# Moving the tail of the first FFN layer into the first mixing pass, and rearranging the hand-over from the mixing passes to the second FFN layer

A Trainium2 kernel in raw Bass, reviewed for correctness before it was run.

## The reference

~~~python
import numpy as np
import jax
import jax.numpy as jnp
def _softmax(x, axis=-1):
    return jax.nn.softmax(x, axis=axis)
def _gelu(x):
    return jax.nn.gelu(x, approximate=True)
def _silu(x):
    return jax.nn.silu(x)
def _sigmoid(x):
    return jax.nn.sigmoid(x)
def _layernorm(x, axis=-1, eps=1e-05):
    m = jnp.mean(x, axis=axis, keepdims=True)
    v = jnp.var(x, axis=axis, keepdims=True)
    return (x - m) / jnp.sqrt(v + eps)
def _scatter_add(tgt, idx, src, axis=0):
    return tgt.at[idx].add(src)
def _segment_sum(src, seg, n):
    return jax.ops.segment_sum(src, seg, n)
kernel_name = 'mk_macaron_d1_jaxref_r8_c68d62'
def setup_inputs(seed: int=0):
    np.random.seed(seed)
    _w = jnp.asarray
    def _L0_attn_setup():
        import jax, jax.numpy as jnp
        import numpy as np
        SHIFTS = (-32, -16, -4, -1, 1, 4, 16, 32)
        LN_EPS = 1e-05
        key = jax.random.key(seed)
        k_x, k_g, k_v, k_gm, k_bt = jax.random.split(key, 5)
        B, L, D = (4, 512, 128)
        n = len(SHIFTS) + 1
        scale = 1.0 / np.sqrt(D)
        x = jax.random.normal(k_x, (B, L, D), dtype=jnp.float32)
        gate_W = jax.random.normal(k_g, (n * D, D), dtype=jnp.float32) * scale
        value_W = jax.random.normal(k_v, (D, D), dtype=jnp.float32) * scale
        gamma = jnp.ones((D,), dtype=jnp.float32)
        beta = jnp.zeros((D,), dtype=jnp.float32)
        return {'x': x, 'gate_W': gate_W, 'value_W': value_W, 'gamma': gamma, 'beta': beta}
    _L0_attn_in = _L0_attn_setup()
    def _L0_ffn_setup():
        import jax, jax.numpy as jnp
        import numpy as np
        HIDDEN = 128
        NUM_EXPERTS = 8
        TOP_K = 2
        key = jax.random.key(seed)
        k_x, k_r, k_w1, k_w2 = jax.random.split(key, 4)
        x = jax.random.normal(k_x, (4, 256, HIDDEN), dtype=jnp.float32)
        router_w = jax.random.normal(k_r, (NUM_EXPERTS, HIDDEN), dtype=jnp.float32) * HIDDEN ** (-0.5)
        w1 = jax.random.normal(k_w1, (NUM_EXPERTS, HIDDEN, 2 * HIDDEN), dtype=jnp.float32) * HIDDEN ** (-0.5)
        w2 = jax.random.normal(k_w2, (NUM_EXPERTS, 2 * HIDDEN, HIDDEN), dtype=jnp.float32) * (2 * HIDDEN) ** (-0.5)
        return {'x': x, 'router_w': router_w, 'w1': w1, 'w2': w2}
    _L0_ffn_in = _L0_ffn_setup()
    _d = {'L0_attn_x': _L0_attn_in['x'], 'L0_attn_gate_W': _L0_attn_in['gate_W'], 'L0_attn_value_W': _L0_attn_in['value_W'], 'L0_attn_gamma': _L0_attn_in['gamma'], 'L0_attn_beta': _L0_attn_in['beta'], 'L0_ffn_router_w': _L0_ffn_in['router_w'], 'L0_ffn_w1': _L0_ffn_in['w1'], 'L0_ffn_w2': _L0_ffn_in['w2']}
    _x0 = _d['L0_attn_x']
    _d['L0_attn_x'] = jax.random.normal(jax.random.fold_in(jax.random.key(seed), 1), (4, 1024, 128), dtype=_x0.dtype)
    del _x0
    return _d
def reference(L0_attn_x, L0_attn_gate_W, L0_attn_value_W, L0_attn_gamma, L0_attn_beta, L0_ffn_router_w, L0_ffn_w1, L0_ffn_w2):
    def _L0_attn_ref(x, gate_W, value_W, gamma, beta):
        import jax, jax.numpy as jnp
        import numpy as np
        SHIFTS = (-32, -16, -4, -1, 1, 4, 16, 32)
        LN_EPS = 1e-05
        B, L, D = x.shape
        n = len(SHIFTS) + 1
        v = jnp.einsum('bld,ed->ble', x, value_W)
        stacked = jnp.stack([v] + [jnp.roll(v, -s, axis=1) for s in SHIFTS], axis=2)
        gates = jax.nn.sigmoid(jnp.einsum('bld,ed->ble', x, gate_W))
        gates = gates.reshape(B, L, n, D)
        out = jnp.sum(stacked * gates, axis=2)
        mu = jnp.mean(out, axis=-1, keepdims=True)
        var = jnp.mean(jnp.square(out - mu), axis=-1, keepdims=True)
        return (out - mu) * jax.lax.rsqrt(var + LN_EPS) * gamma + beta
    def _L0_ffn_ref(x, router_w, w1, w2):
        import jax, jax.numpy as jnp
        import numpy as np
        HIDDEN = 128
        NUM_EXPERTS = 8
        TOP_K = 2
        bsz, seq, hidden = x.shape
        tokens = x.reshape(-1, hidden)
        logits = tokens @ router_w.T
        topk_vals, topk_idx = jax.lax.top_k(logits, TOP_K)
        weights = jax.nn.softmax(topk_vals, axis=-1)
        h = jnp.einsum('td,edf->etf', tokens, w1)
        h = jax.nn.gelu(h, approximate=False)
        out_all = jnp.einsum('etf,efd->etd', h, w2)
        out_ted = jnp.transpose(out_all, (1, 0, 2))
        gathered = jnp.take_along_axis(out_ted, topk_idx[:, :, None], axis=1)
        output = jnp.sum(weights[:, :, None] * gathered, axis=1)
        return output.reshape(bsz, seq, hidden)
    x = L0_attn_x
    x = x + 0.5 * _L0_ffn_ref(_layernorm(x, axis=-1), L0_ffn_router_w, L0_ffn_w1, L0_ffn_w2)
    x = x + _L0_attn_ref(_layernorm(x, axis=-1), L0_attn_gate_W, L0_attn_value_W, L0_attn_gamma, L0_attn_beta)
    x = x + 0.5 * _L0_ffn_ref(_layernorm(x, axis=-1), L0_ffn_router_w, L0_ffn_w1, L0_ffn_w2)
    return x
_drawn_inputs = setup_inputs
def setup_inputs(seed=0):
    import zlib
    import numpy as np
    out = dict(_drawn_inputs(seed))
    spreads = {'L0_attn_gamma': (1.0, 0.2), 'L0_attn_beta': (0.0, 0.1)}
    factors = {}
    for name, (base, spread) in spreads.items():
        noise = np.random.default_rng([zlib.crc32(name.encode()), seed]).standard_normal(out[name].shape)
        drawn = base * np.exp(spread * noise) if base else spread * noise
        out[name] = jnp.asarray(drawn.astype(out[name].dtype))
    for name, factor in factors.items():
        out[name] = (out[name] * factor).astype(out[name].dtype)
    return out
~~~

## The kernel before

This version passed the check below.

~~~python
from contextlib import ExitStack
import concourse.bass as bass
from concourse import mybir
F32 = mybir.dt.float32
F32R = mybir.dt.float32r
ALU = mybir.AluOpType
ACT = mybir.ActivationFunctionType
AX_X = mybir.AxisListType.X
P = 128
SHIFTS = (0, -32, -16, -4, -1, 1, 4, 16, 32)
LN_EPS = 1e-05
BELOW_ALL = -3.0e38
def macaron_program(nc, x_in, gate_W, value_W, gamma, beta, router_w, w1, w2, out):
    BATCH, SEQ, D = x_in.shape
    E, _, FF = w1.shape
    T = BATCH * SEQ
    BLK = 512
    TPB = BLK // P
    NB = T // BLK
    BPS = SEQ // BLK
    FH = FF // P
    NS = len(SHIFTS)
    U = NS + 1
    HALO = max(SHIFTS)
    LAG = 3
    HB = 4
    TPS = SEQ // P
    assert D == P and FH == 2 and BPS == 2 and E % HB == 0 and LAG < HB and E == 8
    MIXW_ROUNDS = (range(0, 4), range(4, 8), range(8, U))
    MIXW_STEPS = (0, 1, 4)
    POOL_UNITS = (2, 5, 8)
    DVE_UNITS = tuple(u for u in range(1, U) if u not in POOL_UNITS)
    NPU, NDU = len(POOL_UNITS), len(DVE_UNITS)
    x_tiles = x_in.rearrange("b s d -> (b s) d").rearrange("(n p) d -> p n d", p=P)
    out_tiles = out.rearrange("b s d -> (b s) d").rearrange("(n p) d -> p n d", p=P)
    def zero(n):
        return isinstance(n, int) and n == 0
    with ExitStack() as ctx:
        def sb(name, shape, dt=F32):
            return ctx.enter_context(nc.sbuf_tensor(name, shape, dt))
        def psum(name, shape):
            return ctx.enter_context(nc.psum_tensor(name, shape, F32))
        def sem(name):
            return ctx.enter_context(nc.semaphore(name))
        x_res = sb("x_res", [P, NB * TPB, D])
        xT_hi = sb("xT_hi", [P, NB, BLK], F32R)
        xT_lo = sb("xT_lo", [P, NB, BLK], F32R)
        w1_hi = sb("w1_hi", [P, E, FF], F32R)
        w1_lo = sb("w1_lo", [P, E, FF], F32R)
        w2_hi = sb("w2_hi", [P, E, FH, D], F32R)
        w2_lo = sb("w2_lo", [P, E, FH, D], F32R)
        mix_hi = sb("mix_hi", [P, U, P], F32R)
        mix_lo = sb("mix_lo", [P, U, P], F32R)
        rt_hi = sb("rt_hi", [P, E], F32R)
        rt_lo = sb("rt_lo", [P, E], F32R)
        gelu_h = sb("gelu_h", [P, 2, FH, BLK])
        scaled_h = sb("scaled_h", [P, HB, FH, BLK])
        h_hi = sb("h_hi", [P, HB, FH, BLK], F32R)
        h_lo = sb("h_lo", [P, HB, FH, BLK], F32R)
        pool_mix = sb("pool_mix", [P, 2, SEQ])
        v_pad = sb("v_pad", [P, 2, SEQ + 2 * HALO])
        mixed = sb("mixed", [P, SEQ])
        z_mix = sb("z_mix", [P, TPS, D])
        xn_ffn = sb("xn_ffn", [P, TPB, D])
        xn_mix = sb("xn_mix", [P, TPB, D])
        yT = sb("yT", [P, BLK])
        lgT = sb("lgT", [P, BLK])
        wT = sb("wT", [P, 2, BLK], F32R)
        sel = sb("sel", [P, E, P], F32R)
        sel_raw = sb("sel_raw", [P, E, P])
        rt_raw = sb("rt_raw", [E, D])
        ident = sb("ident", [P, P])
        gamma_b = sb("gamma_b", [P, D])
        beta_b = sb("beta_b", [P, D])
        stats = sb("stats", [P, 2, TPB, 6])
        mv = sb("mv", [P, 2, TPB, 2])
        veps = sb("veps", [P, 2, TPB])
        rstd = sb("rstd", [P, 2, TPB])
        stats_o = sb("stats_o", [P, TPS, 6])
        mv_o = sb("mv_o", [P, TPS, 2])
        veps_o = sb("veps_o", [P, TPS])
        rstd_o = sb("rstd_o", [P, TPS])
        nbias_o = sb("nbias_o", [P, TPS])
        m_half = sb("m_half", [P, TPS])
        eps_c = sb("eps_c", [P, TPS])
        wait_pad = sb("wait_pad", [P, 1])
        rank = sb("rank", [P, TPB, E])
        top = sb("top", [P, 8, TPB])
        pick = sb("pick", [P, 6, TPB, E])
        w16 = sb("w16", [P, TPB, 2 * E])
        ps_up = psum("ps_up", [P, 2, FH, BLK])
        ps_out = psum("ps_out", [P, 2, BLK])
        ps_t = psum("ps_t", [P, TPB, P])
        ps_r = psum("ps_r", [P, BLK])
        ps_y, ps_w = ps_out[:, 0, :], ps_out[:, 1, :]
        logits = ps_r[:, :].rearrange("p (t c) -> p t c", c=P)[:, :, 0:E]
        w1_raw = scaled_h[:, 0:2, :, :].rearrange("p a k c -> p (a k c)").rearrange("p (e f) -> p e f", e=E)
        w2_raw = scaled_h[:, 2:4, :, :].rearrange("p a k c -> p (a k c)").rearrange("p (e k d) -> p e k d", e=E, k=FH)
        mix_raw = pool_mix[:, :, :].rearrange("p a c -> p (a c)")[:, 0:U * D].rearrange("p (u d) -> p u d", u=U)
        acc_d, prod_d = gelu_h[:, 0, :, :].rearrange("p k c -> p (k c)"), gelu_h[:, 1, :, :].rearrange("p k c -> p (k c)")
        acc_p, prod_p = pool_mix[:, 0, :], pool_mix[:, 1, :]
        s_x0, s_x1, s_w1, s_w2, s_rt, s_mixw, s_gb = (sem(n) for n in ("x0_in", "x1_in", "w1_in", "w2_in", "rt_in", "mixw_in", "gb_in"))
        s_zero, s_const = sem("consts_cleared"), sem("consts_ready")
        s_sel, s_rank, s_pad = sem("sel_ready"), sem("rank_ready"), sem("rows_cleared")
        s_rtT, s_rts = sem("router_turned"), sem("router_split")
        s_w1h, s_w1l, s_w2h, s_w2l = (sem(n) for n in ("w1_hi_ready", "w1_lo_ready", "w2_hi_ready", "w2_lo_ready"))
        s_mixT, s_mixh, s_mixl = sem("mixw_turned"), sem("mixw_hi_ready"), sem("mixw_lo_ready")
        class Norm:
            def __init__(self, n):
                self.link, self.stat, self.veps, self.rstd, self.xn, self.turned, self.split = (
                    sem(f"{n}_{k}") for k in ("link", "stats_ready", "veps_ready", "rstd_ready", "xn_ready", "turned", "split"))
        nf, nm = Norm("ffn"), Norm("mix")
        s_lg, s_lgT, s_lgt = sem("logitsT_ready"), sem("logitsT_copied"), sem("logits_ready")
        s_tl, s_gap, s_tanh, s_w16, s_wt, s_wT = (sem(n) for n in ("top_link", "gap_ready", "tanh_ready", "w16_ready", "wT_turned", "wT_ready"))
        s_up, s_bc, s_gelu, s_scaled, s_hi, s_lo, s_down = (
            sem(n) for n in ("up_done", "weights_spread", "gelu_done", "scaled_done", "h_hi_done", "h_lo_done", "down_done"))
        s_yT, s_yt, s_xnew = sem("yT_copied"), sem("y_turned"), sem("x_updated")
        s_mm, s_v, s_gate, s_dg, s_pg, s_dl, s_pl = (
            sem(n) for n in ("mix_product_done", "value_copied", "gate_ready", "dve_gate_used", "pool_gate_used", "dve_mix_link", "pool_mix_link"))
        s_psum_p, s_mixed, s_ot, s_ol, s_ostat, s_oveps, s_orstd, s_nb, s_z, s_zg, s_xb, s_xmix = (
            sem(n) for n in ("pool_sum_ready", "mixed_ready", "mixed_turned", "out_link", "out_stats_ready", "out_veps_ready",
                             "out_rstd_ready", "out_bias_ready", "z_ready", "z_gamma_ready", "x_beta_ready", "x_mixed"))
        s_out = sem("out_stored")
        def xblk(b):
            return x_res[:, bass.ds(b * TPB, TPB), :]
        block = ctx.enter_context(nc.Block())
        @block.sync
        def _(sp):
            sp.dma_start(x_res[:, 0:TPB, :], x_tiles[:, 0:TPB, :]).then_inc(s_x0, 16)
            sp.dma_start(w1_raw, w1.rearrange("e d f -> d e f")).then_inc(s_w1, 16)
            sp.dma_start(rt_raw[:], router_w).then_inc(s_rt, 16)
            sp.dma_start(w2_raw, w2.rearrange("e (k p) d -> p e k d", p=P)).then_inc(s_w2, 16)
            sp.dma_start(mix_raw[:, 0:1, :], value_W.rearrange("(u e) d -> e u d", e=P)).then_inc(s_mixw, 16)
            sp.dma_start(mix_raw[:, 1:U, :], gate_W.rearrange("(u e) d -> e u d", e=P)).then_inc(s_mixw, 16)
            sp.dma_start(x_res[:, TPB:, :], x_tiles[:, TPB:, :]).then_inc(s_x1, 16)
            sp.dma_start(gamma_b[:], gamma.rearrange("(a d) -> a d", a=1).partition_broadcast(P)).then_inc(s_gb, 16)
            sp.dma_start(beta_b[:], beta.rearrange("(a d) -> a d", a=1).partition_broadcast(P)).then_inc(s_gb, 16)
            with sp.Fori(0, NB) as b:
                sp.wait_ge(s_xnew, b + NB + 1)
                sp.dma_start(out_tiles[:, bass.ds(b * TPB, TPB), :], xblk(b)).then_inc(s_out, 16)
            sp.wait_ge(s_out, 16 * NB)
        @block.tensor
        def _(pe):
            def turn_x(s, xn, n, free):
                pe.wait_ge(s.xn, n + 1)
                for sm, v in free:
                    pe.wait_ge(sm, v)
                for j in range(TPB):
                    t = pe.transpose(ps_t[:, j, :], xn[:, j, :], ident[:])
                t.then_inc(s.turned, 1)
            def router(b, n):
                pe.wait_ge(nf.split, 2 * n + 2)
                if not zero(n):
                    pe.wait_ge(s_wT, n)
                pe.matmul(ps_r[0:E, :], rt_hi[:], xT_hi[:, bass.ds(b, 1), :], start=True, stop=False)
                pe.matmul(ps_r[0:E, :], rt_hi[:], xT_lo[:, bass.ds(b, 1), :], start=False, stop=False)
                pe.matmul(ps_r[0:E, :], rt_lo[:], xT_hi[:, bass.ds(b, 1), :], start=False, stop=True).then_inc(s_lg, 1)
            def turn_logits(n):
                pe.wait_ge(s_lgT, n + 1)
                for j in range(TPB):
                    t = pe.transpose(ps_r[:, j * P:(j + 1) * P], lgT[:, j * P:(j + 1) * P], ident[:])
                t.then_inc(s_lgt, 1)
            def turn_weights(n):
                pe.wait_ge(s_w16, n + 1)
                for j in range(TPB):
                    t = pe.transpose(ps_r[0:2 * E, j * P:(j + 1) * P], w16[:, j, :], ident[:])
                t.then_inc(s_wt, 1)
            def up(b, e, g, warm):
                if warm:
                    pe.wait_ge(s_gelu, g - 1)
                for k in range(FH):
                    w = slice(k * P, (k + 1) * P)
                    pe.matmul(ps_up[:, e % 2, k, :], w1_hi[:, e, w], xT_hi[:, bass.ds(b, 1), :], start=True, stop=False)
                    pe.matmul(ps_up[:, e % 2, k, :], w1_hi[:, e, w], xT_lo[:, bass.ds(b, 1), :], start=False, stop=False)
                    t = pe.matmul(ps_up[:, e % 2, k, :], w1_lo[:, e, w], xT_hi[:, bass.ds(b, 1), :], start=False, stop=True)
                t.then_inc(s_up, 1)
            def spread(e, g, n, par):
                if e == 0:
                    pe.wait_ge(s_wT, n + 1)
                if not zero(g):
                    pe.wait_ge(s_scaled, g)
                pe.matmul(ps_w, sel[:, e, :], wT[:, bass.ds(par, 1), :], start=True, stop=True).then_inc(s_bc, 1)
            def down(e, g, n):
                pe.wait_ge(s_hi, g + 1)
                pe.wait_ge(s_lo, g + 1)
                if e == 0 and not zero(n):
                    pe.wait_ge(s_yT, n)
                for k in range(FH):
                    pe.matmul(ps_y, w2_hi[:, e, k, :], h_hi[:, e % HB, k, :], start=(e == 0 and k == 0), stop=False)
                    pe.matmul(ps_y, w2_lo[:, e, k, :], h_hi[:, e % HB, k, :], start=False, stop=False)
                    t = pe.matmul(ps_y, w2_hi[:, e, k, :], h_lo[:, e % HB, k, :], start=False, stop=(e == E - 1 and k == FH - 1))
                t.then_inc(s_down, 1)
            def turn_y(n, free):
                pe.wait_ge(s_yT, n + 1)
                for sm, v in free:
                    pe.wait_ge(sm, v)
                for j in range(TPB):
                    t = pe.transpose(ps_t[:, j, :], yT[:, j * P:(j + 1) * P], ident[:])
                t.then_inc(s_yt, 1)
            def ffn_block(layer, b, first, last, second=False):
                n = layer * NB + b
                cold = first and layer == 0
                for e in range(E):
                    g = n * E + e
                    if first and e == 0:
                        pe.wait_ge(nf.split, 2 * n + 2)
                    if cold and e % 2 == 0:
                        pe.wait_ge(s_w1l, e // 2 + 1)
                    up(b, e, g, not (cold and e < 2))
                    if cold and e == 0:
                        turn_weights(0)
                    if cold and e in MIXW_STEPS:
                        turn_mix_weights(MIXW_STEPS.index(e))
                    if e == 4 and not last:
                        turn_logits(n + 1)
                    if e >= LAG:
                        if cold and (e - LAG) % 2 == 0:
                            pe.wait_ge(s_w2l, (e - LAG) // 2 + 1)
                        down(e - LAG, g - LAG, n)
                    elif not first:
                        down(e - LAG + E, g - LAG, n - 1)
                    if e == 2 and not last:
                        if cold:
                            free = [(s_mixl, 2)]
                        elif second and layer == 0:
                            free = [(s_mixl, 3)]
                        elif first or second:
                            free = []
                        else:
                            free = [(nm.split, 2 * b - 2)] if layer == 0 else [(s_xnew, n - 1)]
                        turn_x(nf, xn_ffn, n + 1, free)
                    if e == 3 and not first:
                        if not last:
                            free = [(nf.split, 2 * n + 4)]
                        else:
                            free = [(nm.split, 2 * b - 2)] if layer == 0 else [(s_xnew, n - 1)]
                        turn_y(n - 1, free)
                    if e == 3 and not last:
                        router(b + 1, n + 1)
                    if e == 6 and layer == 0 and not first:
                        turn_x(nm, xn_mix, b - 1, [(s_xnew, b)])
                    spread(e, g, n, b % 2)
                    if e == 7 and not last:
                        turn_weights(n + 1)
            def ffn_layer(layer):
                ffn_block(layer, 0, True, False)
                if layer == 0:
                    ffn_block(layer, 1, False, False, second=True)
                with pe.Fori(2 - layer, NB - 1) as b:
                    ffn_block(layer, b, False, False)
                ffn_block(layer, NB - 1, False, True)
                n = layer * NB + NB - 1
                for e in range(E - LAG, E):
                    down(e, n * E + e, n)
                turn_y(n, [(nm.split, 2 * NB - 2)] if layer == 0 else [(s_xnew, n)])
                if layer == 0:
                    turn_x(nm, xn_mix, NB - 1, [(s_xnew, NB)])
            def turn_mix_weights(r):
                if r == 0:
                    pe.wait_ge(s_mixw, 32)
                elif r == 1:
                    pe.wait_ge(s_mixl, 1)
                else:
                    pe.wait_ge(nf.split, 4)
                for k, u in enumerate(MIXW_ROUNDS[r]):
                    t = pe.transpose(ps_t[:, k, :], mix_raw[:, u, :], ident[:])
                t.then_inc(s_mixT, 1)
            def turn_mixed(i):
                pe.wait_ge(s_mixed, i + 1)
                if not zero(i):
                    pe.wait_ge(s_z, i)
                for j in range(TPS):
                    t = pe.transpose(ps_out[:, j // TPB, (j % TPB) * P:(j % TPB + 1) * P], mixed[:, j * P:(j + 1) * P], ident[:])
                t.then_inc(s_ot, 1)
            def mix_seq(i, first, last=False):
                for u in range(U):
                    if last and u == 5:
                        turn_x(nf, xn_ffn, NB, [(nm.split, 2 * NB)])
                    if last and u == 7:
                        router(0, NB)
                    if last and u == 9:
                        turn_logits(NB)
                    q = i * U + u
                    if not (first and u < 2):
                        if u == 0:
                            pe.wait_ge(s_gate, i * NS - 1)
                        elif u == 1:
                            pe.wait_ge(s_gate, i * NS)
                        elif u == 2:
                            pe.wait_ge(s_v, i + 1)
                        else:
                            pe.wait_ge(s_gate, i * NS + u - 2)
                    for k in range(BPS):
                        if u == 0:
                            pe.wait_ge(nm.split, 4 * i + 2 * k + 2)
                        xb = bass.ds(i * BPS + k, 1)
                        pe.matmul(ps_up[:, u % 2, k, :], mix_hi[:, u, :], xT_hi[:, xb, :], start=True, stop=False)
                        pe.matmul(ps_up[:, u % 2, k, :], mix_hi[:, u, :], xT_lo[:, xb, :], start=False, stop=False)
                        t = pe.matmul(ps_up[:, u % 2, k, :], mix_lo[:, u, :], xT_hi[:, xb, :], start=False, stop=True)
                    t.then_inc(s_mm, 1)
                    if u == 4 and not first:
                        turn_mixed(i - 1)
            pe.wait_ge(s_const, 1)
            pe.wait_ge(s_rt, 16)
            pe.transpose(ps_t[:, 0, 0:E], rt_raw[:], ident[0:E, 0:E]).then_inc(s_rtT, 1)
            turn_x(nf, xn_ffn, 0, [(s_rts, 2)])
            router(0, 0)
            turn_logits(0)
            pe.wait_ge(s_sel, 1)
            ffn_layer(0)
            mix_seq(0, True)
            with pe.Fori(1, BATCH - 1) as i:
                mix_seq(i, False)
            mix_seq(BATCH - 1, False, last=True)
            turn_weights(NB)
            turn_mixed(BATCH - 1)
            pe.wait_ge(s_z, BATCH)
            ffn_layer(1)
        @block.scalar
        def _(act):
            def logits_copy(n):
                if zero(n):
                    act.wait_ge(s_pad, 2)
                act.wait_ge(s_lg, n + 1)
                act.activation(lgT[0:E, :], ps_r[0:E, :], ACT.Copy).then_inc(s_lgT, 1)
            def gap_tanh(n):
                act.wait_ge(s_gap, n + 1)
                act.activation(top[:, 5, :], top[:, 4, :], ACT.Tanh, scale=0.5).then_inc(s_tanh, 1)
            def norm_round(s, b, n):
                act.wait_ge(s.turned, n + 1)
                act.activation(xT_hi[:, bass.ds(b, 1), :], ps_t[:], ACT.Copy).then_inc(s.split, 1)
            def weights_copy(n, par):
                act.wait_ge(s_wt, n + 1)
                act.activation(wT[0:2 * E, bass.ds(par, 1), :], ps_r[0:2 * E, :], ACT.Copy).then_inc(s_wT, 1)
            def gelu(e, g, warm):
                act.wait_ge(s_up, g + 1)
                if warm:
                    act.wait_ge(s_scaled, g - 1)
                act.activation(gelu_h[:, e % 2, :, :], ps_up[:, e % 2, :, :], ACT.Gelu).then_inc(s_gelu, 1)
            def h_round(e, g, warm):
                act.wait_ge(s_scaled, g + 1)
                if warm:
                    act.wait_ge(s_down, g - HB + 1)
                act.activation(h_hi[:, e % HB, :, :], scaled_h[:, e % HB, :, :], ACT.Copy).then_inc(s_hi, 1)
            def y_copy(n):
                act.wait_ge(s_down, (n + 1) * E)
                if not zero(n):
                    act.wait_ge(s_yt, n)
                act.activation(yT[:], ps_y, ACT.Copy).then_inc(s_yT, 1)
            def ffn_block(layer, b, first, last):
                n = layer * NB + b
                cold = first and layer == 0
                for e in range(E):
                    g = n * E + e
                    if e == 0 and not first:
                        weights_copy(n, b % 2)
                    if e == 3 and not last:
                        norm_round(nf, b + 1, n + 1)
                    if e == LAG and not first:
                        y_copy(n - 1)
                    if e == 4 and not last:
                        logits_copy(n + 1)
                    if e == 7 and layer == 0 and not first:
                        norm_round(nm, b - 1, b - 1)
                    if cold and e - 1 in MIXW_STEPS:
                        mix_weights_round(MIXW_STEPS.index(e - 1))
                    gelu(e, g, not (cold and e < 2))
                    if cold and e == 0:
                        weights_copy(0, 0)
                    if e == 6 and not last:
                        gap_tanh(n + 1)
                    if e >= 1:
                        h_round(e - 1, g - 1, not (cold and e - 1 < HB))
                    elif not first:
                        h_round(E - 1, g - 1, True)
            def ffn_layer(layer):
                ffn_block(layer, 0, True, False)
                with act.Fori(1, NB - 1) as b:
                    ffn_block(layer, b, False, False)
                ffn_block(layer, NB - 1, False, True)
                n = layer * NB + NB - 1
                h_round(E - 1, n * E + E - 1, True)
                y_copy(n)
                if layer == 0:
                    norm_round(nm, NB - 1, NB - 1)
            def mix_weights_round(r):
                us = MIXW_ROUNDS[r]
                act.wait_ge(s_mixT, r + 1)
                act.activation(mix_hi[:, us[0]:us[-1] + 1, :], ps_t[:, 0:len(us), :], ACT.Copy).then_inc(s_mixh, 1)
            def normalise_out(i):
                act.wait_ge(s_nb, i + 1)
                act.wait_ge(s_ot, i + 1)
                if not zero(i):
                    act.wait_ge(s_xmix, i)
                for j in range(TPS):
                    t = act.activation(z_mix[:, j, :], ps_out[:, j // TPB, (j % TPB) * P:(j % TPB + 1) * P], ACT.Identity,
                                       bias=nbias_o[:, j:j + 1], scale=rstd_o[:, j:j + 1])
                t.then_inc(s_z, 1)
            def gate(i, u, first):
                act.wait_ge(s_mm, i * U + u + 1)
                prev, turn = (u - HB, 0) if u > HB else ({1: 9, 2: 6, 3: 7, 4: 8}[u], 1)
                if not (first and turn):
                    if prev in POOL_UNITS:
                        act.wait_ge(s_pg, (i - turn) * NPU + POOL_UNITS.index(prev) + 1)
                    else:
                        act.wait_ge(s_dg, (i - turn) * NDU + DVE_UNITS.index(prev) + 1)
                act.activation(scaled_h[:, (u - 1) % HB, :, :], ps_up[:, u % 2, :, :], ACT.Sigmoid).then_inc(s_gate, 1)
            def value_copy(i, first):
                act.wait_ge(s_mm, i * U + 1)
                v = v_pad[:, bass.ds(i % 2, 1), :].rearrange("p a c -> p (a c)")
                pv = ps_up[:, 0, :, :].rearrange("p k c -> p (k c)")
                act.activation(v[:, HALO:HALO + SEQ], pv, ACT.Copy)
                act.activation(v[:, 0:HALO], pv[:, SEQ - HALO:SEQ], ACT.Copy)
                act.activation(v[:, HALO + SEQ:], pv[:, 0:HALO], ACT.Copy).then_inc(s_v, 1)
            def mix_seq(i, first, last=False):
                value_copy(i, first)
                for u in range(1, U):
                    gate(i, u, first)
                    if last and u == 5:
                        norm_round(nf, 0, NB)
                    if last and u == 7:
                        logits_copy(NB)
                if not first:
                    normalise_out(i - 1)
                if last:
                    gap_tanh(NB)
                    weights_copy(NB, 0)
            act.wait_ge(s_w1, 16)
            act.activation(w1_hi[:, 0:2, :], w1_raw[:, 0:2, :], ACT.Copy).then_inc(s_w1h, 1)
            act.activation(w1_hi[:, 2:E, :], w1_raw[:, 2:E, :], ACT.Copy).then_inc(s_w1h, 1)
            norm_round(nf, 0, 0)
            logits_copy(0)
            gap_tanh(0)
            ffn_layer(0)
            act.wait_ge(s_lo, NB * E)
            mix_seq(0, True)
            with act.Fori(1, BATCH - 1) as i:
                mix_seq(i, False)
            mix_seq(BATCH - 1, False, last=True)
            normalise_out(BATCH - 1)
            ffn_layer(1)
        @block.vector
        def _(dve):
            def norm_stats(s, w, xb, n):
                for j in range(TPB):
                    t = dve.bn_stats(stats[:, w, j, :], xb(j))
                t.then_inc(s.link, 1)
                dve.wait_ge(s.link, n + 1)
                dve.memset(wait_pad[:], 0.0)
                for j in range(TPB):
                    t = dve.bn_aggr(mv[:, w, j, :], stats[:, w, j, :])
                t.then_inc(s.stat, 1)
            def norm_apply(s, w, xb, xn, n):
                dve.wait_ge(s.rstd, n + 1)
                for j in range(TPB):
                    t = dve.tensor_scalar(xn[:, j, :], xb(j), mv[:, w, j, 0:1], rstd[:, w, j:j + 1], ALU.subtract, ALU.mult)
                t.then_inc(s.xn, 1)
            def norm_split(s, b, n):
                dve.wait_ge(s.split, 2 * n + 1)
                src = ps_t[:, :, :].rearrange("p j c -> p (j c)")
                hi = xT_hi[:, bass.ds(b, 1), :].rearrange("p a c -> p (a c)")
                lo = xT_lo[:, bass.ds(b, 1), :].rearrange("p a c -> p (a c)")
                dve.tensor_tensor(lo, src, hi.bitcast(F32), ALU.subtract).then_inc(s.split, 1)
            TOP_LINKS = 17
            def link(t, n, k):
                t.then_inc(s_tl, 1)
                dve.wait_ge(s_tl, TOP_LINKS * n + k)
            def spread_e(ap):
                return ap.unsqueeze(2).broadcast_to([P, TPB, E])
            def best(n):
                v1, r1, v2, r2, gap = (top[:, k, :] for k in range(5))
                k1, s1, lg2, k2, s2 = (pick[:, k, :, :] for k in range(5))
                dve.wait_ge(s_lgt, n + 1)
                link(dve.tensor_reduce(v1, logits, AX_X, ALU.max), n, 1)
                link(dve.tensor_tensor(k1, logits, spread_e(v1), ALU.is_equal), n, 2)
                link(dve.tensor_tensor(k1, k1, rank[:], ALU.mult), n, 3)
                link(dve.tensor_reduce(r1, k1, AX_X, ALU.max), n, 4)
                link(dve.tensor_tensor(s1, k1, spread_e(r1), ALU.is_equal), n, 5)
                link(dve.scalar_tensor_tensor(lg2, s1, BELOW_ALL, logits, ALU.mult, ALU.add), n, 6)
            def second_best(n):
                v1, r1, v2, r2, gap = (top[:, k, :] for k in range(5))
                k1, s1, lg2, k2, s2 = (pick[:, k, :, :] for k in range(5))
                link(dve.tensor_reduce(v2, lg2, AX_X, ALU.max), n, 7)
                dve.tensor_tensor(gap, v1, v2, ALU.subtract).then_inc(s_gap, 1)
                link(dve.tensor_tensor(k2, lg2, spread_e(v2), ALU.is_equal), n, 8)
                link(dve.tensor_tensor(k2, k2, rank[:], ALU.mult), n, 9)
                link(dve.tensor_reduce(r2, k2, AX_X, ALU.max), n, 10)
                link(dve.tensor_tensor(s2, k2, spread_e(r2), ALU.is_equal), n, 11)
            def expert_weights(n):
                th, wa, wb = (top[:, k, :] for k in (5, 6, 7))
                s1, s2, wsum = pick[:, 1, :, :], pick[:, 4, :, :], pick[:, 5, :, :]
                dve.wait_ge(s_tanh, n + 1)
                link(dve.tensor_scalar(wa, th, 0.25, 0.25, ALU.mult, ALU.add), n, 12)
                link(dve.tensor_scalar(wb, th, -0.25, 0.25, ALU.mult, ALU.add), n, 13)
                link(dve.tensor_tensor(s1, s1, spread_e(wa), ALU.mult), n, 14)
                link(dve.tensor_tensor(s2, s2, spread_e(wb), ALU.mult), n, 15)
                link(dve.tensor_tensor(wsum, s1, s2, ALU.add), n, 16)
                link(dve.tensor_copy(w16[:, :, 0:E].bitcast(F32R), wsum), n, 17)
                dve.tensor_tensor(w16[:, :, E:2 * E], wsum, w16[:, :, 0:E], ALU.subtract).then_inc(s_w16, 1)
            def mix_weights_rest(r):
                us = MIXW_ROUNDS[r]
                w = slice(us[0], us[-1] + 1)
                dve.wait_ge(s_mixh, r + 1)
                dve.tensor_tensor(mix_lo[:, w, :], ps_t[:, 0:len(us), :], mix_hi[:, w, :].bitcast(F32), ALU.subtract).then_inc(s_mixl, 1)
            def scale_h(e, g, warm):
                dve.wait_ge(s_gelu, g + 1)
                dve.wait_ge(s_bc, g + 1)
                if warm:
                    dve.wait_ge(s_lo, g - HB + 1)
                w = ps_w.unsqueeze(1).broadcast_to([P, FH, BLK])
                dve.tensor_tensor(scaled_h[:, e % HB, :, :], gelu_h[:, e % 2, :, :], w, ALU.mult).then_inc(s_scaled, 1)
            def residual(b, n):
                dve.wait_ge(s_yt, n + 1)
                dve.tensor_tensor(xblk(b), ps_t[:], xblk(b), ALU.add).then_inc(s_xnew, 1)
            def xtile(b):
                return lambda j: x_res[:, bass.ds(b * TPB + j, 1), :].rearrange("p a d -> p (a d)")
            def ffn_block(layer, b, first, last):
                n = layer * NB + b
                cold = first and layer == 0
                for e in range(E):
                    g = n * E + e
                    if cold and e == 0:
                        dve.wait_ge(s_w1l, E // 2)
                    if cold and e == 2:
                        dve.wait_ge(s_w2l, E // 2)
                    scale_h(e, g, not (cold and e < HB))
                    if not last:
                        if e == 0:
                            if cold:
                                dve.wait_ge(s_x1, 16)
                            norm_stats(nf, 0, xtile(b + 1), n + 1)
                        if e == 1:
                            norm_apply(nf, 0, xtile(b + 1), xn_ffn, n + 1)
                        if e == 2:
                            norm_split(nf, b + 1, n + 1)
                        if e == 4:
                            best(n + 1)
                    if e == 3 and not first:
                        residual(b - 1, n - 1)
                    if layer == 0 and not first:
                        if e == 3:
                            dve.wait_ge(s_xnew, n)
                            dve.memset(wait_pad[:], 0.0)
                            norm_stats(nm, 1, xtile(b - 1), b - 1)
                        if e == 5:
                            norm_apply(nm, 1, xtile(b - 1), xn_mix, b - 1)
                        if e == 7:
                            norm_split(nm, b - 1, b - 1)
                    if not last:
                        if e == 5:
                            second_best(n + 1)
                        if e == 6:
                            expert_weights(n + 1)
                    if cold and e in MIXW_STEPS:
                        mix_weights_rest(MIXW_STEPS.index(e))
                    if layer == 1 and first and e == 4:
                        mix_residual(BATCH - 1)
            def ffn_layer(layer):
                ffn_block(layer, 0, True, False)
                with dve.Fori(1, NB - 1) as b:
                    ffn_block(layer, b, False, False)
                ffn_block(layer, NB - 1, False, True)
                n = layer * NB + NB - 1
                residual(NB - 1, n)
                if layer == 0:
                    dve.wait_ge(s_xnew, NB)
                    norm_stats(nm, 1, xtile(NB - 1), NB - 1)
                    norm_apply(nm, 1, xtile(NB - 1), xn_mix, NB - 1)
                    norm_split(nm, NB - 1, NB - 1)
            MIX_LINKS = 2 * NDU - 1
            def mix_gates(i, first, last=False):
                v = v_pad[:, bass.ds(i % 2, 1), :].rearrange("p a c -> p (a c)")
                dve.wait_ge(s_v, i + 1)
                for m, u in enumerate(DVE_UNITS):
                    if m == 0 and not first:
                        dve.wait_ge(s_mixed, i)
                    if m > 1:
                        dve.wait_ge(s_dl, i * (NDU - 1) + m - 1)
                    dve.wait_ge(s_gate, i * NS + u)
                    g = scaled_h[:, (u - 1) % HB, :, :].rearrange("p k c -> p (k c)")
                    vs = v[:, HALO + SHIFTS[u - 1]:HALO + SHIFTS[u - 1] + SEQ]
                    dve.tensor_tensor(acc_d if m == 0 else prod_d, g, vs, ALU.mult).then_inc(s_dg, 1)
                    if m > 0:
                        dve.wait_ge(s_dg, i * NDU + m + 1)
                        dve.tensor_tensor(acc_d, acc_d, prod_d, ALU.add).then_inc(s_dl, 1)
                    if m == 1 and not first:
                        mix_stats(i - 1)
                    if m == 3 and not first:
                        mix_bias(i - 1)
                    if last:
                        if m == 0:
                            norm_stats(nf, 0, xtile(0), NB)
                        if m == 2:
                            norm_apply(nf, 0, xtile(0), xn_ffn, NB)
                        if m == 3:
                            norm_split(nf, 0, NB)
                dve.wait_ge(s_dl, (i + 1) * (NDU - 1))
                dve.wait_ge(s_psum_p, i + 1)
                if not first:
                    dve.wait_ge(s_ot, i)
                dve.tensor_tensor(mixed[:], acc_d, acc_p, ALU.add).then_inc(s_mixed, 1)
                if not first:
                    mix_residual(i - 1)
            def mix_stats(i):
                dve.wait_ge(s_ot, i + 1)
                for j in range(TPS):
                    t = dve.bn_stats(stats_o[:, j, :], ps_out[:, j // TPB, (j % TPB) * P:(j % TPB + 1) * P])
                t.then_inc(s_ol, 1)
                dve.wait_ge(s_ol, i + 1)
                if not zero(i):
                    dve.wait_ge(s_z, i)
                dve.memset(wait_pad[:], 0.0)
                for j in range(TPS):
                    t = dve.bn_aggr(mv_o[:, j, :], stats_o[:, j, :])
                t.then_inc(s_ostat, 1)
            def mix_bias(i):
                dve.wait_ge(s_orstd, i + 1)
                dve.scalar_tensor_tensor(nbias_o[:], mv_o[:, :, 0], -1.0, rstd_o[:], ALU.mult, ALU.mult).then_inc(s_nb, 1)
            def mix_residual(i):
                dve.wait_ge(s_zg, i + 1)
                dve.wait_ge(s_xb, i + 1)
                xs = x_res[:, bass.ds(i * TPS, TPS), :]
                dve.tensor_tensor(xs, xs, z_mix[:], ALU.add).then_inc(s_xmix, 1)
            for e in range(E):
                t = dve.memset(rank[:, :, e:e + 1], float(E - e))
            t.then_inc(s_rank, 1)
            dve.memset(lgT[:], 0.0).then_inc(s_pad, 1)
            dve.memset(wT[:].bitcast(F32), 0.0).then_inc(s_pad, 1)
            dve.wait_ge(s_x0, 16)
            norm_stats(nf, 0, lambda j: x_res[:, j, :], 0)
            dve.wait_ge(s_rtT, 1)
            dve.tensor_copy(rt_hi[:], ps_t[:, 0, 0:E]).then_inc(s_rts, 1)
            dve.wait_ge(s_rts, 1)
            dve.tensor_tensor(rt_lo[:], ps_t[:, 0, 0:E], rt_hi[:].bitcast(F32), ALU.subtract).then_inc(s_rts, 1)
            norm_apply(nf, 0, lambda j: x_res[:, j, :], xn_ffn, 0)
            dve.wait_ge(s_w2, 16)
            dve.tensor_copy(w2_hi[:], w2_raw).then_inc(s_w2h, 1)
            norm_split(nf, 0, 0)
            dve.wait_ge(s_const, 2)
            dve.tensor_copy(sel[:], sel_raw[:]).then_inc(s_sel, 1)
            dve.wait_ge(s_rank, 1)
            best(0)
            second_best(0)
            expert_weights(0)
            ffn_layer(0)
            mix_gates(0, True)
            with dve.Fori(1, BATCH - 1) as i:
                mix_gates(i, False)
            mix_gates(BATCH - 1, False, last=True)
            best(NB)
            second_best(NB)
            expert_weights(NB)
            mix_stats(BATCH - 1)
            mix_bias(BATCH - 1)
            ffn_layer(1)
        @block.gpsimd
        def _(pool):
            def norm_rstd(s, w, n):
                pool.wait_ge(s.stat, n + 1)
                pool.tensor_tensor(veps[:, w, :], mv[:, w, :, 1], eps_c[:, 0:TPB], ALU.add).then_inc(s.veps, 1)
                pool.wait_ge(s.veps, n + 1)
                pool.tensor_tensor(rstd[:, w, :], veps[:, w, :], m_half[:, 0:TPB], ALU.pow).then_inc(s.rstd, 1)
            def h_rest(e, g, warm):
                pool.wait_ge(s_hi, g + 1)
                if warm:
                    pool.wait_ge(s_down, g - HB + 1)
                pool.tensor_tensor(h_lo[:, e % HB, :, :], scaled_h[:, e % HB, :, :], h_hi[:, e % HB, :, :].bitcast(F32),
                                   ALU.subtract).then_inc(s_lo, 1)
            def ffn_block(layer, b, first, last):
                n = layer * NB + b
                cold = first and layer == 0
                for e in range(E):
                    g = n * E + e
                    if e == 0 and not last:
                        norm_rstd(nf, 0, n + 1)
                    if e == 4 and layer == 0 and not first:
                        norm_rstd(nm, 1, b - 1)
                    h_rest(e, g, not (cold and e < HB))
            def ffn_layer(layer):
                ffn_block(layer, 0, True, False)
                with pool.Fori(1, NB - 1) as b:
                    ffn_block(layer, b, False, False)
                ffn_block(layer, NB - 1, False, True)
            def mix_gates(i, first, last=False):
                v = v_pad[:, bass.ds(i % 2, 1), :].rearrange("p a c -> p (a c)")
                pool.wait_ge(s_v, i + 1)
                for m, u in enumerate(POOL_UNITS):
                    pool.wait_ge(s_gate, i * NS + u)
                    if m == 0 and not first:
                        pool.wait_ge(s_mixed, i)
                    if m > 1:
                        pool.wait_ge(s_pl, i * (NPU - 2) + m - 1)
                    g = scaled_h[:, (u - 1) % HB, :, :].rearrange("p k c -> p (k c)")
                    vs = v[:, HALO + SHIFTS[u - 1]:HALO + SHIFTS[u - 1] + SEQ]
                    pool.tensor_tensor(acc_p if m == 0 else prod_p, g, vs, ALU.mult).then_inc(s_pg, 1)
                    if m > 0:
                        pool.wait_ge(s_pg, i * NPU + m + 1)
                        t = pool.tensor_tensor(acc_p, acc_p, prod_p, ALU.add)
                        t.then_inc(s_psum_p if m == NPU - 1 else s_pl, 1)
                    if m == 1 and not first:
                        out_rstd(i - 1)
                    if last and m == 0:
                        norm_rstd(nf, 0, NB)
                if not first:
                    add_beta(i - 1)
                    times_gamma(i - 1)
            def add_beta(i):
                xs = x_res[:, bass.ds(i * TPS, TPS), :]
                pool.tensor_tensor(xs, xs, beta_b[:].unsqueeze(1).broadcast_to([P, TPS, D]), ALU.add).then_inc(s_xb, 1)
            def out_rstd(i):
                pool.wait_ge(s_ostat, i + 1)
                pool.tensor_tensor(veps_o[:], mv_o[:, :, 1], eps_c[:], ALU.add).then_inc(s_oveps, 1)
                pool.wait_ge(s_oveps, i + 1)
                pool.tensor_tensor(rstd_o[:], veps_o[:], m_half[:], ALU.pow).then_inc(s_orstd, 1)
            def times_gamma(i):
                pool.wait_ge(s_z, i + 1)
                pool.tensor_tensor(z_mix[:], z_mix[:], gamma_b[:].unsqueeze(1).broadcast_to([P, TPS, D]), ALU.mult).then_inc(s_zg, 1)
            pool.memset(ident[:], 0.0)
            pool.memset(sel_raw[:], 0.0)
            pool.memset(eps_c[:], LN_EPS)
            pool.memset(m_half[:], -0.5).then_inc(s_zero, 1)
            pool.wait_ge(s_zero, 1)
            pool.affine_select(out=ident[:], in_=ident[:], compare_op=ALU.not_equal, fill=1.0,
                               base=0, pattern=[[-1, P]], channel_multiplier=1).then_inc(s_const, 1)
            norm_rstd(nf, 0, 0)
            for k in range(2):
                if k:
                    pool.wait_ge(s_zero, 2)
                t = pool.affine_select(out=sel_raw[:], in_=sel_raw[:], compare_op=ALU.not_equal, fill=1.0,
                                       base=-k * E, pattern=[[-1, E], [0, P]], channel_multiplier=1)
                t.then_inc(s_const if k else s_zero, 1)
            for c in range(0, E, 2):
                if c in (0, 2):
                    pool.wait_ge(s_w1h, 1 + c // 2)
                pool.tensor_tensor(w1_lo[:, c:c + 2, :], w1_raw[:, c:c + 2, :], w1_hi[:, c:c + 2, :].bitcast(F32),
                                   ALU.subtract).then_inc(s_w1l, 1)
            pool.wait_ge(s_w2h, 1)
            for c in range(0, E, 2):
                pool.tensor_tensor(w2_lo[:, c:c + 2, :, :], w2_raw[:, c:c + 2, :, :], w2_hi[:, c:c + 2, :, :].bitcast(F32),
                                   ALU.subtract).then_inc(s_w2l, 1)
            ffn_layer(0)
            norm_rstd(nm, 1, NB - 1)
            pool.wait_ge(s_gb, 32)
            pool.wait_ge(s_xnew, NB)
            mix_gates(0, True)
            with pool.Fori(1, BATCH - 1) as i:
                mix_gates(i, False)
            mix_gates(BATCH - 1, False, last=True)
            out_rstd(BATCH - 1)
            add_beta(BATCH - 1)
            times_gamma(BATCH - 1)
            ffn_layer(1)
_INS = ['L0_attn_x', 'L0_attn_gate_W', 'L0_attn_value_W', 'L0_attn_gamma', 'L0_attn_beta', 'L0_ffn_router_w', 'L0_ffn_w1', 'L0_ffn_w2']
def kernel(**inputs):
    import numpy as _np
    import concourse.bacc as _bacc
    from concourse import mybir as _mybir
    from concourse.bass_utils import run_bass_kernel_spmd as _run
    nc = _bacc.Bacc("TRN2", target_bir_lowering=False, num_devices=1)
    arrays, args = {}, []
    for name in _INS:
        a = _np.ascontiguousarray(inputs[name])
        arrays[f"in_{name}_dram"] = a
        args.append(nc.dram_tensor(f"in_{name}_dram", a.shape, _mybir.dt.from_np(a.dtype), kind="ExternalInput").ap())
    shape = arrays["in_L0_attn_x_dram"].shape
    args.append(nc.dram_tensor("out_0_dram", shape, _mybir.dt.float32, kind="ExternalOutput").ap())
    macaron_program(nc, *args)
    r = _run(nc, [arrays], core_ids=[0])
    return r.results[0]["out_0_dram"]
~~~

## The change

The kernel runs FFN, shift-mix and FFN on five hand-synchronised engines, and both phase boundaries left engines idle. The first mixing pass needs only blocks 0 and 1, so the last block's residual, layer norm and split into `xT_hi`/`xT_lo` move inside that pass. At the other boundary, the last sequence's output normalisation moves behind the first `up` product of the second FFN. The transposes, router and logits steps for that FFN are re-spaced so that TensorE and ScalarE wait less, and `add_beta` moves earlier on GpSimd.

~~~diff
--- before.py
+++ after.py
@@ -238,8 +238,10 @@
                     if e == 3 and not last:
                         router(b + 1, n + 1)
                     if e == 6 and layer == 0 and not first:
                         turn_x(nm, xn_mix, b - 1, [(s_xnew, b)])
+                    if layer == 1 and first and e == 0:
+                        pe.wait_ge(s_z, BATCH)
                     spread(e, g, n, b % 2)
                     if e == 7 and not last:
                         turn_weights(n + 1)
             def ffn_layer(layer):
@@ -251,11 +253,10 @@
                 ffn_block(layer, NB - 1, False, True)
                 n = layer * NB + NB - 1
                 for e in range(E - LAG, E):
                     down(e, n * E + e, n)
-                turn_y(n, [(nm.split, 2 * NB - 2)] if layer == 0 else [(s_xnew, n)])
-                if layer == 0:
-                    turn_x(nm, xn_mix, NB - 1, [(s_xnew, NB)])
+                if layer == 1:
+                    turn_y(n, [(s_xnew, n)])
             def turn_mix_weights(r):
                 if r == 0:
                     pe.wait_ge(s_mixw, 32)
                 elif r == 1:
@@ -273,14 +274,16 @@
                     t = pe.transpose(ps_out[:, j // TPB, (j % TPB) * P:(j % TPB + 1) * P], mixed[:, j * P:(j + 1) * P], ident[:])
                 t.then_inc(s_ot, 1)
             def mix_seq(i, first, last=False):
                 for u in range(U):
-                    if last and u == 5:
-                        turn_x(nf, xn_ffn, NB, [(nm.split, 2 * NB)])
+                    if first and u == 2:
+                        turn_y(NB - 1, [(nm.split, 2 * NB - 2)])
+                    if first and u == 7:
+                        turn_x(nm, xn_mix, NB - 1, [(s_xnew, NB)])
                     if last and u == 7:
+                        turn_x(nf, xn_ffn, NB, [])
+                    if last and u == 9:
                         router(0, NB)
-                    if last and u == 9:
-                        turn_logits(NB)
                     q = i * U + u
                     if not (first and u < 2):
                         if u == 0:
                             pe.wait_ge(s_gate, i * NS - 1)
@@ -311,11 +314,11 @@
             mix_seq(0, True)
             with pe.Fori(1, BATCH - 1) as i:
                 mix_seq(i, False)
             mix_seq(BATCH - 1, False, last=True)
+            turn_logits(NB)
+            turn_mixed(BATCH - 1)
             turn_weights(NB)
-            turn_mixed(BATCH - 1)
-            pe.wait_ge(s_z, BATCH)
             ffn_layer(1)
         @block.scalar
         def _(act):
             def logits_copy(n):
@@ -364,8 +367,10 @@
                         norm_round(nm, b - 1, b - 1)
                     if cold and e - 1 in MIXW_STEPS:
                         mix_weights_round(MIXW_STEPS.index(e - 1))
                     gelu(e, g, not (cold and e < 2))
+                    if layer == 1 and first and e == 0:
+                        normalise_out(BATCH - 1)
                     if cold and e == 0:
                         weights_copy(0, 0)
                     if e == 6 and not last:
                         gap_tanh(n + 1)
@@ -380,10 +385,8 @@
                 ffn_block(layer, NB - 1, False, True)
                 n = layer * NB + NB - 1
                 h_round(E - 1, n * E + E - 1, True)
                 y_copy(n)
-                if layer == 0:
-                    norm_round(nm, NB - 1, NB - 1)
             def mix_weights_round(r):
                 us = MIXW_ROUNDS[r]
                 act.wait_ge(s_mixT, r + 1)
                 act.activation(mix_hi[:, us[0]:us[-1] + 1, :], ps_t[:, 0:len(us), :], ACT.Copy).then_inc(s_mixh, 1)
@@ -415,12 +418,14 @@
             def mix_seq(i, first, last=False):
                 value_copy(i, first)
                 for u in range(1, U):
                     gate(i, u, first)
-                    if last and u == 5:
+                    if first and u == 7:
+                        norm_round(nm, NB - 1, NB - 1)
+                    if last and u == 7:
                         norm_round(nf, 0, NB)
-                    if last and u == 7:
-                        logits_copy(NB)
+                if last:
+                    logits_copy(NB)
                 if not first:
                     normalise_out(i - 1)
                 if last:
                     gap_tanh(NB)
@@ -436,9 +441,8 @@
             mix_seq(0, True)
             with act.Fori(1, BATCH - 1) as i:
                 mix_seq(i, False)
             mix_seq(BATCH - 1, False, last=True)
-            normalise_out(BATCH - 1)
             ffn_layer(1)
         @block.vector
         def _(dve):
             def norm_stats(s, w, xb, n):
@@ -560,15 +564,10 @@
                 with dve.Fori(1, NB - 1) as b:
                     ffn_block(layer, b, False, False)
                 ffn_block(layer, NB - 1, False, True)
                 n = layer * NB + NB - 1
-                residual(NB - 1, n)
-                if layer == 0:
-                    dve.wait_ge(s_xnew, NB)
-                    norm_stats(nm, 1, xtile(NB - 1), NB - 1)
-                    norm_apply(nm, 1, xtile(NB - 1), xn_mix, NB - 1)
-                    norm_split(nm, NB - 1, NB - 1)
-            MIX_LINKS = 2 * NDU - 1
+                if layer == 1:
+                    residual(NB - 1, n)
             def mix_gates(i, first, last=False):
                 v = v_pad[:, bass.ds(i % 2, 1), :].rearrange("p a c -> p (a c)")
                 dve.wait_ge(s_v, i + 1)
                 for m, u in enumerate(DVE_UNITS):
@@ -591,10 +590,20 @@
                         if m == 0:
                             norm_stats(nf, 0, xtile(0), NB)
                         if m == 2:
                             norm_apply(nf, 0, xtile(0), xn_ffn, NB)
+                        if m == 4:
+                            norm_split(nf, 0, NB)
+                    if first:
+                        if m == 0:
+                            residual(NB - 1, NB - 1)
+                        if m == 1:
+                            dve.wait_ge(s_xnew, NB)
+                            norm_stats(nm, 1, xtile(NB - 1), NB - 1)
                         if m == 3:
-                            norm_split(nf, 0, NB)
+                            norm_apply(nm, 1, xtile(NB - 1), xn_mix, NB - 1)
+                        if m == 4:
+                            norm_split(nm, NB - 1, NB - 1)
                 dve.wait_ge(s_dl, (i + 1) * (NDU - 1))
                 dve.wait_ge(s_psum_p, i + 1)
                 if not first:
                     dve.wait_ge(s_ot, i)
@@ -696,14 +705,17 @@
                     if m > 0:
                         pool.wait_ge(s_pg, i * NPU + m + 1)
                         t = pool.tensor_tensor(acc_p, acc_p, prod_p, ALU.add)
                         t.then_inc(s_psum_p if m == NPU - 1 else s_pl, 1)
+                    if m == 0 and not first:
+                        add_beta(i - 1)
+                    if m == 1 and first:
+                        norm_rstd(nm, 1, NB - 1)
                     if m == 1 and not first:
                         out_rstd(i - 1)
                     if last and m == 0:
                         norm_rstd(nf, 0, NB)
                 if not first:
-                    add_beta(i - 1)
                     times_gamma(i - 1)
             def add_beta(i):
                 xs = x_res[:, bass.ds(i * TPS, TPS), :]
                 pool.tensor_tensor(xs, xs, beta_b[:].unsqueeze(1).broadcast_to([P, TPS, D]), ALU.add).then_inc(s_xb, 1)
@@ -738,11 +750,9 @@
             for c in range(0, E, 2):
                 pool.tensor_tensor(w2_lo[:, c:c + 2, :, :], w2_raw[:, c:c + 2, :, :], w2_hi[:, c:c + 2, :, :].bitcast(F32),
                                    ALU.subtract).then_inc(s_w2l, 1)
             ffn_layer(0)
-            norm_rstd(nm, 1, NB - 1)
             pool.wait_ge(s_gb, 32)
-            pool.wait_ge(s_xnew, NB)
             mix_gates(0, True)
             with pool.Fori(1, BATCH - 1) as i:
                 mix_gates(i, False)
             mix_gates(BATCH - 1, False, last=True)
~~~

## The check

The check is the build for the chip, then a run in the instruction-level simulator with its race detector on. The run must end, and the outputs must be finite and agree with the reference within bounds. The ways it can end:

A. it passes
B. a data race: two accesses to the same memory (SBUF, PSUM or DRAM) that nothing orders, a PSUM bank conflict among them
C. a semaphore race: a wait that different increments can meet, or an increment or clear that is not ordered with a wait and can change what the wait sees
D. deadlock or hang: instructions wait on each other for ever, whether the build finds the cycle, the simulator stops, or the run times out
E. NaN or inf turns up in an output or on the way
F. wrong values: finite, but they differ from the reference by more than the check allows
G. a read of memory that was never written or still holds another tile's data, or an access out of bounds
H. the build refuses the kernel: no space, an operand or instruction that the hardware rules do not allow, or a check of the builder such as low-precision accumulation
I. the chip stops the program with an error

## The review, before the run

Sizes: NB=8, BATCH=4, U=10, NS=9, E=8. DVE_UNITS=(1,3,4,6,7,9) and POOL_UNITS=(2,5,8).

**Block 7 inside mixing pass 0 (deadlock).**
- PE at u=2 runs `turn_y(NB - 1, [(nm.split, 2 * NB - 2)])`. It needs s_yT=8, which ACT's `y_copy(7)` gives before its `mix_seq`, and nm.split=14, which block 7's e=7 gives.
- DVE m=0 runs `residual` on s_yt=8, giving s_xnew=8. At m=1 it runs `norm_stats`, giving nm.stat=8.
- Pool runs `norm_rstd` after m=1, which needs only gate 5. DVE m=3 (gate 6) runs `norm_apply`, giving nm.xn=8.
- PE turns it before product 7. Gate 6 needs product 6 and Pool's use of gate 2, neither of which waits for product 7, so no cycle forms.
- ACT rounds after gate 7 (nm.split=15). DVE splits at m=4 (nm.split=16).

**ps_t.** `turn_y(7)` follows nm.split 14 (block 6 consumed). `turn_x(nm, 7)` follows `s_xnew` 8 (residual has read). The last pass's `turn_x(nf, xn_ffn, NB, [])` has no free list. However, PE already waited at u=0, k=1 for `nm.split, 4 * i + 2 * k + 2` = 16, so block 7's split is finished.

**ps_up at entry to pass 0.** Products 0 and 1 skip the gate waits. The last `down` waits for s_hi=64, which follows gelu 63 through s_scaled. Both halves are free.

**yT and ps_y.** `turn_mixed(0)` overwrites ps_out in pass 1, after PE waited for s_yT=8 in pass 0. The next `y_copy(8)` waits for s_yt=8.

**x_res on Pool.** The removed `pool.wait_ge(s_xnew, NB)` protected `add_beta`. Pool now waits for nm.stat=8 in pass 0, and DVE waited for s_xnew=8 before producing it. Later `add_beta` calls follow `s_mixed`. `add_beta(2)` touches blocks 4 and 5 while DVE reads block 0. `add_beta(3)` follows block 7's `norm_apply`. `mix_residual` still waits for s_xb.

**Last pass.**
- DVE m=2 applies nf norm 8 after Pool's m=0 `norm_rstd`, and PE turns it before product 7.
- ACT rounds after gate 7 (nf.split=17). DVE splits at m=4 (18). PE's `router(0, NB)` waits for 18 before product 9.
- ACT copies the logits after gate 9, and `turn_logits(NB)` follows the loop.
- `mix_residual(2)` needs s_z=3, which ACT raises after `logits_copy` and before `gap_tanh(8)`. `best(8)` follows on DVE. No cycle.
- xT block 0 is overwritten while pass 3 reads only blocks 6 and 7.

**Deferred `normalise_out(3)`: the place that deserves the least trust.**
- PE runs `turn_mixed(3)` (s_mixed=4, s_z=3), `turn_weights(8)`, then `up(0)`, which touches only ps_up. Gates 8 and 9 have finished reading ps_up, because `turn_logits` waited for s_lgT=9.
- ACT's gelu 64 overwrites acc_d. Its s_up=65 follows PE's wait for s_mixed=4, after DVE's last read.
- `normalise_out(3)` needs s_nb=4: DVE `mix_stats(3)`, Pool `out_rstd(3)`, DVE `mix_bias(3)`. All three precede those engines' FFN work, and none needs spread 0.
- `pe.wait_ge(s_z, BATCH)` stands before the first `spread`, which is the first writer of ps_out in layer 1. The first `down` comes at e=3.
- z_mix is guarded by s_xmix=3. rstd_o and nbias_o are guarded by s_z=3 inside `mix_stats(3)`.

**Other buffers.** xn_mix, mv[:,1] and rstd[:,1] for block 7 are rewritten only after block 6's readers finished, through the nm.split and nm.rstd chains. ps_r is guarded by s_wT=8 in `router(0, 8)`, then by s_lgT and s_w16.

**Counts.** s_yt, nm.turned and s_xnew each still gain one per block; nm.split gains two, alternating ACT then DVE in a strict chain. s_z and s_xb still reach 4. Layer 1 keeps its tail `turn_y` and `residual`. `MIX_LINKS` was unused.

**Build and numerics.** Every moved call has the same operands and static indices as before. The arithmetic is unchanged, and no new tensor appears.

A 91%, B 4%, C 1%, D 2%, E 0.5%, F 1%, G 0.2%, H 0.2%, I 0.1%.
Forecast: A

## The result

The version passed the check.

## An earlier try

An earlier version of this change deadlocked:

~~~text
DeadlockException: Deadlock detected!
simulate(): machine quiescent with 8 timeline(s) still parked — deadlock:
  core 0 I-1185: parked on SemWait { wait: SyncWait { sync_type: semaphore, id: 169, ant_name: Some("z_ready"), wait_mode: sem_ge_imm, wait_value: Some(4), wait_reg: None }, receive_overhead_ns: 12 }
  core 0 I-2168: parked on SemWait { wait: SyncWait { sync_type: semaphore, id: 144, ant_name: Some("up_done"), wait_mode: sem_ge_imm, wait_value: Some(66), wait_reg: None }, receive_overhead_ns: 4 }
  core 0 I-3232: parked on SemWait { wait: SyncWait { sync_type: semaphore, id: 145, ant_name: Some("weights_spread"), wait_mode: sem_ge_imm, wait_value: Some(65), wait_reg: None }, receive_overhead_ns: 11 }
  core 0 I-3843: parked on SemWait { wait: SyncWait { sync_type: semaphore, id: 169, ant_name: Some("z_ready"), wait_mode: sem_ge_imm, wait_value: Some(4), wait_reg: None }, receive_overhead_ns: 35 }
  core 0 I-3845: parked on DeviceAcquire { device: Engine { engine: Pool, component: WAIT_STAGE }, role: OTHER, parts: DeviceParts { mask: 65535, mode: 0 } }
[cut]
~~~

From that version to this one:

~~~diff
--- before.py
+++ after.py
@@ -368,7 +368,7 @@
                     if cold and e - 1 in MIXW_STEPS:
                         mix_weights_round(MIXW_STEPS.index(e - 1))
                     gelu(e, g, not (cold and e < 2))
-                    if layer == 1 and first and e == 1:
+                    if layer == 1 and first and e == 0:
                         normalise_out(BATCH - 1)
                     if cold and e == 0:
                         weights_copy(0, 0)
~~~

## Which parts matter

Each of these was run through the same check:

- the change without its part at lines 242 to 257 (from `spread(e, g, n, b % 2)`) of the kernel before: deadlocked ("DeadlockException: Deadlock detected! / simulate(): machine quiescent with 13 timeline(s) still parked — deadlock: /   core 0 I-1978: parked on SemWait { wait: SyncWait { sync_type: semaphore, id: 154, ant_name: Some("mix_product_done"), wait_mode: sem_ge_imm, wait_value: Some(1), wait_reg: None }, receive_overhead_ns: 8 }")
- the change without its part at lines 277 to 317 (from `if last and u == 5:`) of the kernel before: deadlocked ("DeadlockException: Deadlock detected! / simulate(): machine quiescent with 33 timeline(s) still parked — deadlock: /   core 0 I-1976: parked on SemWait { wait: SyncWait { sync_type: semaphore, id: 157, ant_name: Some("dve_gate_used"), wait_mode: sem_ge_imm, wait_value: Some(2), wait_reg: None }, receive_overhead_ns: 8 }")
- the change without its part at lines 564 to 596 (from `residual(NB - 1, n)`) of the kernel before: deadlocked ("DeadlockException: Deadlock detected! / simulate(): machine quiescent with 15 timeline(s) still parked — deadlock: /   core 0 I-1980: parked on SemWait { wait: SyncWait { sync_type: semaphore, id: 157, ant_name: Some("dve_gate_used"), wait_mode: sem_ge_imm, wait_value: Some(1), wait_reg: None }, receive_overhead_ns: 8 }")

## Why

The version passed, so no access was found unordered and no wait was left unmet. The riskiest places follow.

**The deferred `normalise_out(BATCH - 1)`.** The order in layer 1, block 0:
- PE runs `up` for e=0, then `pe.wait_ge(s_z, BATCH)`, then `spread` 0, then `up` for e=1.
- ACT runs `gelu` for e=0 (g=64, s_up ≥ 65), then `normalise_out(3)`, which raises s_z to 4, then `gelu` for e=1 (s_up ≥ 66).

PE's first product needs nothing from the deferred step, and ACT reaches it after one gelu, so the wait is met. Its scale and bias come from `mix_stats(3)`, `out_rstd(3)` and `mix_bias(3)`. All three stand before `ffn_layer(1)` on their engines.

The earlier try put the call after the gelu for e=1, and the run names the cycle. ACT is parked on `up_done` 66, ahead in its code of the step that raises s_z. PE is parked on `z_ready` 4, ahead of the second `up`. Each holds what the other waits for. `weights_spread` 65 (DVE's first `scale_h`) and the other `z_ready` 4 (it fits Pool's `times_gamma`) hang on that cycle.

The wait itself keeps `spread` 0 off `ps_out` while ACT still reads the last turned sequence. Dropping it alone should give a PSUM race; not run.

**Block 7 inside pass 0.** PE, DVE and, by reading the code, ACT must move their shares together.
- PE part left out: the old tail still runs `turn_x(nm, ...)` before `mix_seq(0)`, waiting for nm.xn 8. DVE now gives that at m=3, after s_v. s_v needs ACT's `value_copy`, parked on `mix_product_done` 1, which PE gives only after its tail.
- The mixing part of PE left out: nobody turns block 7's y. DVE counts s_dg to 1 and then waits for s_yt 8 in `residual`. ACT's gate 7 parks on `dve_gate_used` 2.
- DVE part left out: `norm_apply` stands before `mix_gates` and waits for rstd 8. Pool now makes that after m=1, behind gate 5. ACT's gate 5 parks on `dve_gate_used` 1, which DVE's m=0 gives.

The placing is tight. `norm_apply` at m=3 needs gate 6, and product 6 precedes PE's `turn_x` before product 7. At m=4, DVE would first wait for gate 7, hence for product 7, which stands behind that `turn_x`: a cycle, not run.

**`ps_t` without a free list.** `turn_x(nf, xn_ffn, NB, [])` is safe because PE already waited at u=0, k=1 of the last pass for nm.split 16, so block 7's split has read the bank.

**`add_beta` without `pool.wait_ge(s_xnew, NB)`.** Pool's `norm_rstd(nm, 1, NB - 1)` waits for nm.stat 8, and DVE waits for `s_xnew` 8 before producing that. Later calls also stand behind `s_mixed`.

**Not settled.** No run leaves out the ACT or Pool parts, the empty free list or the removed Pool wait singly. The first left-out part joins the new s_z wait with the old tail; its first parked line fits the tail, so the s_z wait has no run of its own. The reasons for those rest on reading the code. No timing is shown.

## On a chip

The pass shows values and ordering in the simulator only. The Trainium skill, page "PSUM — Partial Sum Buffer", says two engines on one bank and quadrant at once raise an error on hardware without stalling, so the new order around `ps_out` and `ps_t` must hold there too. Whether the rearrangement saves time on a chip rests on nothing shown.

## The review in hindsight

The forecast was right. The deciding step was to name the deferred `normalise_out(3)` as the place that deserves the least trust and to walk its inputs: `up(0)` "touches only ps_up", gelu 64 waits for s_up=65, and none of the three producers "needs spread 0". The earlier try failed in that very place, one gelu later, so the choice was well aimed.

The walk through block 7 inside pass 0 also matches the left-out runs. It tied several of the steps to a gate or product number, for example `norm_rstd` "which needs only gate 5", and the run with the old DVE part deadlocked through exactly that gate.

One small gap: the review did not say how little slack there is. It could have added that `gelu` for e=1 waits for s_up=66, which PE gives only after the s_z wait, so e=0 is the only slot after a gelu that works.

## What to carry to other kernels

When a step is deferred past a phase boundary on one engine and another engine gets a wait for it, list what the first engine waits for ahead of the deferred step and in it, and check that none of it, directly or through other engines, comes from what the second engine does after its new wait. One loop step too late was enough to deadlock here. When work moves across a boundary, check every engine that takes part in it against the new order: leaving the old order on PE or on DVE alone deadlocked. The first parked line may belong to an engine that is only waiting behind the cause, so follow it back in code order.
